# Decoder block: self-attention, cross-attention and a ternary-weight gated feed-forward

A Trainium2 kernel in Tile, and a series of changes to it. Each change is traced through the code, then its result is given.

The kernel keeps the residual stream `x` as 14 tiles of 128 tokens and runs three phases: self-attention over groups of two batches, cross-attention per batch and head pair, and a feed-forward with ternary weights. In the cross-attention loop each turn issues the scores of one unit, the weighted values of the unit before it, a Strassen-like product for coming keys or values in two parts, and the next unit's queries. PE fills seven `mm` buffers (DVE writes the `mx_b` tile among them) and one `ov_c` buffer in PSUM, Activation and DVE empty them, Pool does sums in SBUF, and `nc.sync` issues the loads and stores. `normalise` puts each batch's attention output into the column ring `coT`, from which `project_out` later contracts blocks of 128 tokens. `tc.manual_schedule(engines=ENGINES)` keeps the compute engines in the order of the code, while Tile supplies the waits between instructions and hands a slot on once the old tile's accesses are done.

## The inputs

The reference program's inputs, by name, type and shape:

~~~text
x: float32 [8, 224, 512]
ctx_768: float32 [8, 750, 384]
L0_attn_norm_w: float32 [512]
L0_attn_Wq: float32 [512, 1024]
L0_attn_Wkv: float32 [512, 2048]
L0_attn_Wo: float32 [1024, 512]
L0_attn_q_gamma: float32 [16, 64]
L0_attn_k_gamma: float32 [16, 64]
L0_xattn_Wq: float32 [512, 1024]
L0_xattn_Wk: float32 [384, 1024]
L0_xattn_Wv: float32 [384, 1024]
L0_xattn_Wo: float32 [1024, 512]
L0_xattn_bo: float32 [512]
L0_ffn_w_gate: float32 [2048, 512]
L0_ffn_w_up: float32 [2048, 512]
L0_ffn_w_down: float32 [512, 2048]
~~~

## The kernel

This version passes the check below. Parts that the changes do not touch are left out, as marked.

~~~python
from contextlib import ExitStack
from functools import partial
import concourse.bass as bass
import concourse.tile as tile
from concourse import mybir
from concourse._compat import with_exitstack
from concourse.masks import make_identity
F32 = mybir.dt.float32
BF16 = mybir.dt.bfloat16
AF = mybir.ActivationFunctionType
ALU = mybir.AluOpType
AX = mybir.AxisListType
PSUM = bass.MemoryType.PSUM
ENGINES = {
    mybir.EngineType.PE,
    mybir.EngineType.DVE,
    mybir.EngineType.Activation,
    mybir.EngineType.Pool,
}
B, S, DIM = 8, 224, 512
SC, CD = 750, 384
HEADS, DH = 16, 64
INNER = HEADS * DH
HID = 2048
P = 128
Q32 = 32
KEYS = ((0, P), (P, S - P))
NT = len(KEYS)
NX = B * S // P
KD = DIM // P
KC = CD // P
NPAIR = HEADS // 2
CT = 125
NCT = SC // CT
HALF = SC // 2
RING = 4 * P
NSUM = 5
QH = 4
NCHUNK = 4
CHUNK = DIM * HID // P // NCHUNK
PIECE = 1024
SOFTCLAMP = 50.0
SCALE = DH**-0.5
RMS_EPS = 1.1920928955078125e-07
LN_EPS = 1e-5
CLIP = 1e-5
ROUND = 12582912.0
@with_exitstack
def decoder_block(ctx: ExitStack, tc: tile.TileContext, a: dict, out: bass.AP):
    nc = tc.nc
    const = ctx.enter_context(tc.tile_pool(name="const", bufs=1))
    resid = ctx.enter_context(tc.tile_pool(name="resid", bufs=1))
    wpool = ctx.enter_context(tc.tile_pool(name="weights", bufs=4))
    stat = ctx.enter_context(tc.tile_pool(name="stat", bufs=4))
    x = [resid.tile([P, DIM], F32, name=f"x{i}") for i in range(NX)]
    x_in = a["x"].rearrange("b s d -> (b s) d")
    x_out = out.rearrange("b s d -> (b s) d")
    def load_x(i):
        nc.sync.dma_start(out=x[i], in_=x_in[i * P : (i + 1) * P, :])
    def load_w(name, k, n, part=0):
        w = wpool.tile([P, k, n], F32, tag="w", name=name)
        src = a[name][:, part * n : (part + 1) * n].rearrange("(k p) n -> p k n", p=P)
        for c in range(0, n, 512):
            nc.sync.dma_start(out=w[:, :, c : c + 512], in_=src[:, :, c : c + 512])
        return w
    ws = [wpool.tile([P, KD, INNER], F32, tag="w", name=n) for n in ("wq", "wk", "wv")]
    def load_cols(j, c0, c1):
        name, at = (("attn_Wq", 0), ("attn_Wkv", 0), ("attn_Wkv", INNER))[j]
        src = a[name].rearrange("(k p) n -> p k n", p=P)
        nc.sync.dma_start(out=ws[j][:, :, c0:c1], in_=src[:, :, at + c0 : at + c1])
    norm_w = const.tile([P, KD, 1], F32, name="norm_w")
    nc.sync.dma_start(out=norm_w[:, :, 0], in_=a["norm_w"])
# ... lines 73 to 77 left out
    gam = const.tile([P, 2, NPAIR, 1], F32, name="gam")
# ... lines 79 to 90 left out
    dram = ctx.enter_context(tc.tile_pool(name="dram", bufs=1, space=bass.MemoryType.DRAM))
    room = wpool.tile([P, KD * INNER], F32, tag="w", name="w_room")
    sums_w = dram.tile([P, 2, NPAIR // 2, NSUM, P], F32, name="w_sums")
    def room_load(j):
        src = a[("xattn_Wk", "xattn_Wv")[j]].rearrange("(k p) n -> p k n", p=P)
        nc.sync.dma_start(
            out=room[:, : KC * INNER].rearrange("p (k n) -> p k n", k=KC), in_=src
        )
# ... lines 99 to 123 left out
    def load_wo():
        src = a["attn_Wo"].rearrange("(k p) n -> p k n", p=P)
        nc.sync.dma_start(out=wo, in_=src)
    ident = const.tile([P, P], F32, name="ident")
    make_identity(nc, ident)
    ident16 = const.tile([P, P], BF16, name="ident16")
    nc.vector.tensor_copy(ident16, ident)
    mhalf = const.tile([P, 1], F32, name="mhalf")
    nc.gpsimd.memset(mhalf, -0.5)
    ones = const.tile([P, P], F32, name="ones")
    nc.gpsimd.memset(ones, 1.0)
    gscale = const.tile([P, 2, NPAIR, 1], F32, name="gscale")
    def rsqrt(y, v):
        nc.gpsimd.tensor_tensor(
            y, v, mhalf.to_broadcast([P, v.shape[-1]]), ALU.pow
        )
    def statistics(y, mv, ve):
        st = stat.tile([P, 6], F32, name="ln_st")
        nc.vector.bn_stats(st, y)
        nc.vector.bn_aggr(mv, st)
        nc.vector.tensor_scalar(ve, mv[:, 1:2], LN_EPS, None, ALU.add)
    def layernorm(tiles):
        n = len(tiles)
        mv = stat.tile([P, n, 2], F32, tag=f"ln_mv{n}", name="ln_mv")
        ve = stat.tile([P, n, 1], F32, tag=f"ln_ve{n}", name="ln_ve")
        rs = stat.tile([P, n, 1], F32, tag=f"ln_rs{n}", name="ln_rs")
# ... lines 150 to 152 left out
        def scale():
            for j, i in enumerate(tiles):
                nc.vector.tensor_scalar(
                    x[i], x[i], mv[:, j, 0:1], rs[:, j, :], ALU.subtract, ALU.mult
                )
        return scale
    def pieces(i):
        at = i * P
        while at < (i + 1) * P:
            b = at // S
            n = min((i + 1) * P, (b + 1) * S) - at
            yield b, at - b * S, at - i * P, n
            at += n
    needs = [
        range(-(-S * b // P), -(-S * (b + 1) // P)) for b in range(B)
    ]
    completes = [range(S * b // P, S * (b + 1) // P) for b in range(B)]
    def key_pieces(i):
        for b, c, at, n in pieces(i):
            while n:
                kt = c // P
                row = c % P
                m = min([n, P - row] + [64 if s == 64 else 32 for s in (row, at) if s])
                yield b, kt, row, at, m
                c, at, n = c + m, at + m, n - m
    def project_out(ps, oT, w, i, name, pairs=(0, NPAIR), mm=None):
        if pairs[0] == 0:
            mm = ps.tile([P, DIM], F32, tag="mm", name=name)
        c = i * P % RING
        for k in range(*pairs):
            nc.tensor.matmul(
                mm,
                lhsT=oT[:, k, c : c + P],
                rhs=w[:, k, :],
                start=(k == 0),
                stop=(k == NPAIR - 1),
            )
        return mm
    G = 2 * S
    NG = B // 2
    NS = NG * NPAIR
    NB = S // Q32
    TAIL = G % P
# ... lines 196 to 198 left out
    with tc.tile_pool(name="a_sb", bufs=2) as sb, tc.tile_pool(
        name="a_mm", bufs=3, space=PSUM
    ) as ps_mm, tc.tile_pool(name="a_sc", bufs=2, space=PSUM) as ps_sc, tc.tile_pool(
        name="a_ov", bufs=1, space=PSUM
    ) as ps_ov, tc.manual_schedule(engines=ENGINES):
        xnT = sb.tile([P, KD, 2 * G], F32, name="xnT", bufs=1)
        rms = stat.tile([P, NX], F32, name="rms", bufs=1)
        rms_rs = stat.tile([P, NX], F32, name="rms_rs", bufs=1)
        trs, mms = {}, {}
        xn, qk, sq_qk, inv, v, oT, rcs = {}, {}, {}, {}, {}, {}, {}
        prs = [sb.tile([P, 2, NT, S], F32, name=f"pr{i}", bufs=1) for i in range(2)]
        for pr in prs:
            nc.gpsimd.memset(pr[KEYS[1][1] :, :, 1], 0.0)
        def square(i):
            sq = sb.tile([P, DIM], F32, name="sq_x", bufs=1)
            nc.scalar.activation(sq, x[i], AF.Square, accum_out=rms[:, i : i + 1])
        def rms_norms(i0, i1):
            r = rms[:, i0:i1]
            nc.vector.tensor_scalar(r, r, 1.0 / DIM, RMS_EPS, ALU.mult, ALU.add)
            rsqrt(rms_rs[:, i0:i1], r)
        def scale_x(i, eng=None):
            xn[i] = sb.tile([P, DIM], F32, name="xn")
            rs = rms_rs[:, i : i + 1]
            if eng is None:
                nc.scalar.activation(xn[i], x[i], AF.Identity, scale=rs)
            else:
                eng.tensor_scalar(xn[i], x[i], rs, None, ALU.mult)
        def transpose_xn(i):
            y = xn.pop(i)
            trs[i] = tr = ps_mm.tile([P, KD, P], F32, tag="mm", name="tr_x")
            for k in range(KD):
                nc.tensor.transpose(tr[:, k, :], y[:, k * P : (k + 1) * P], ident)
        def copy_xn(i):
            c = i * P % (2 * G)
            nc.vector.tensor_tensor(
                xnT[:, :, c : c + P], trs.pop(i), norm_w.to_broadcast([P, KD, P]),
                ALU.mult,
            )
        def project_qk(m):
            for w in range(2):
                block_qk(m, w, (0, G))
        def block_qk(m, w, cols):
            g, hp = divmod(m, NPAIR)
            c0, c1 = cols
            if (w, c0) == (0, 0):
                qk[m] = sb.tile([P, 2, G], F32, name="qk", bufs=3)
                sq_qk[m] = sb.tile([P, 2, G], F32, name="sq_qk")
            if c0 == 0:
                mms[w] = ps_mm.tile([P, G], F32, tag="mm", name="mm_qk")
# ... lines 248 to 259 left out
        def head_norms(m):
            quarter = sb.tile([P, 4 * NB], F32, name="nm_q", bufs=1)
# ... lines 262 to 265 left out
            other = sb.tile([P, 4 * NB], F32, name="nm_o", bufs=1)
# ... lines 267 to 273 left out
            inv[m] = sb.tile([P, 2, 2 * NB, 1], F32, name="nm_i")
            rsqrt(inv[m].rearrange("p w b o -> p (w b o)"), quarter)
        def scale_qk(m):
            rb, r = sq_qk.pop(m), inv.pop(m)
            for w in range(2):
                nc.vector.transpose(rb[:, w], r[:, w].to_broadcast([P, 2 * NB, Q32]))
            for w in range(2):
                nc.vector.scalar_tensor_tensor(
                    qk[m][:, w], qk[m][:, w], gscale[:, w, m % NPAIR, :], rb[:, w],
                    ALU.mult, ALU.mult,
                )
        def project_v(i, c):
            mm = ps_mm.tile([P, 512], F32, tag="mm", name="mm_v")
# ... lines 287 to 295 left out
            for b, kt, row, at, n in key_pieces(i):
                if (b, c) not in v:
                    v[b, c] = sb.tile([P, NT, 512], F32, name="v", bufs=6)
                nc.scalar.copy(v[b, c][row : row + n, kt, :], mm[at : at + n, :])
        def self_scores(m):
            qT, kT = qk[m][:, 0], qk[m][:, 1]
            scs = []
            for u in range(2):
                sc = ps_sc.tile([P, 2, 512], F32, name="sc_a")
# ... lines 305 to 326 left out
        def inverse_sums(m):
            quarter = sb.tile([P, 2, 2, NB, NT, P // Q32], F32, name="sm_q", bufs=1)
# ... lines 329 to 340 left out
            tot = sb.tile([Q32, 2, 2, NB], F32, name="sm_t", bufs=1)
# ... lines 342 to 345 left out
            isum = sb.tile([P, 2, 2 * NB, 1], F32, name="sm_i", bufs=1)
# ... lines 347 to 355 left out
            rcs[m] = sb.tile([P, 2, S], F32, name="rc_a", bufs=1)
            for j in range(2):
# ... lines 358 to 361 left out
                )
            yield
        def self_values(m):
            g, hp = divmod(m, NPAIR)
            ov = ps_ov.tile([P, 2, 256], F32, name="ov_a")
            for u in range(2):
                vt, pr = v[2 * g + u, hp // 4], prs[u]
                for kt, (_, n) in enumerate(KEYS):
                    for j in range(2):
                        h0, c = j * DH, (2 * hp + j) % 8 * DH
                        nc.tensor.matmul(
                            ov[h0 : h0 + DH, u, :S],
                            lhsT=vt[:n, kt, c : c + DH],
                            rhs=pr[:n, j, kt, :],
                            start=(kt == 0),
                            stop=(kt == NT - 1),
                        )
            oT[m] = sb.tile([P, 2, S], F32, name="oT", bufs=14)
            nc.vector.tensor_tensor(oT[m], ov[:, :, :S], rcs.pop(m), ALU.mult)
            if g % 2 == 0:
                if hp == 0:
                    tails[g] = sb.tile([P, NPAIR, P], F32, name="oT_tail", bufs=1)
                nc.gpsimd.tensor_copy(tails[g][:, hp, :TAIL], oT[m][:, 1, S - TAIL :])
            else:
                nc.gpsimd.tensor_copy(
                    tails[g - 1][:, hp, TAIL:], oT[m][:, 0, : P - TAIL]
                )
        def self_output(g, i, hp0=0, hp1=NPAIR):
            if hp0 == 0:
                outs[i] = ps_mm.tile([P, DIM], F32, tag="mm", name="mm_o")
            mm = outs[i]
            at = i * P - g * G
            for hp in range(hp0, hp1):
                if at < 0:
                    lhsT = tails[g - 1][:, hp, :]
                else:
                    lhsT = oT[g * NPAIR + hp].rearrange("p u q -> p (u q)")[:, at : at + P]
                nc.tensor.matmul(
                    mm,
                    lhsT=lhsT,
                    rhs=wo[:, hp, :],
                    start=(hp == 0),
                    stop=(hp == NPAIR - 1),
                )
            if hp1 < NPAIR:
                return
            nc.vector.tensor_tensor(x[i], mm, x[i], ALU.add)
            due.append(i)
        ctx_even = xw = None
        CTX = KC * SC + 4 * HALF
        contexts = {}
        def open_context(b, t):
            contexts[b] = (
                t[:, : KC * SC].rearrange("p (k r s) -> p k r s", k=KC, r=2),
                t[:, KC * SC :].rearrange("p (i s) -> p i s", i=4),
            )
        def load_context(b):
            nc.sync.dma_start(
                out=contexts[b][0].rearrange("p k r s -> p k (r s)"),
                in_=a["ctxT"][b].rearrange("(k p) s -> p k s", p=P),
            )
        def sum_context(b, i):
            c, s = contexts[b]
            y, p, q, op = (
                (s[:, 0], c[:, 0, 1], c[:, 1, 1], ALU.add),
                (s[:, 1], s[:, 0], c[:, 0, 0], ALU.subtract),
                (s[:, 2], c[:, 0, 0], c[:, 0, 1], ALU.subtract),
                (s[:, 3], c[:, 1, 0], s[:, 1], ALU.subtract),
            )[i]
            nc.gpsimd.tensor_tensor(y, p, q, op)
        def load_blocks(j, g):
            src = a[("xattn_Wk", "xattn_Wv")[j]].rearrange("(k p) n -> p k n", p=P)
            c = 2 * g * P
            nc.sync.dma_start(out=xw[:, j, 0:KC], in_=src[:, :, c : c + P])
            nc.sync.dma_start(
                out=xw[:, j, KC : KC + 2], in_=src[:, 1:KC, c + P : c + 2 * P]
            )
            nc.sync.dma_start(out=xw[:, j, KC + 2 :], in_=sums_w[:, j, g])
        tails, outs, due, scales = {}, {}, [], []
        for i in range(4):
            square(i)
# ... lines 443 to 470 left out
        for m in range(NS):
# ... lines 472 to 482 left out
            sums = inverse_sums(m)
            next(sums)
            if m + 2 < NS:
                head_norms(m + 2)
            c = 1 - hp // 4
            tiles = opened[g + hp // 4] if g + hp // 4 < NG else ()
            if hp % 4 < len(tiles):
                project_v(tiles[hp % 4], c)
            for _ in sums:
                pass
            for f in scales:
                f()
            scales.clear()
            ahead = opened[g + 1] if g + 1 < NG else ()
            if 2 <= hp < 2 + len(ahead):
                transpose_xn(ahead[hp - 2])
# ... lines 499 to 508 left out
            for _ in range({0: 2, 1: 3, 3: 2, 4: 3}.get(m, 0)):
                next(room_steps[m // 3])
            if m == 1:
                room_load(1)
            if m == 4:
                load_wo()
            if m == NS - 3:
                xroom = wpool.tile([P, KD * INNER], F32, tag="w", name="xw")
                nw = 2 * (KC + 2 + NSUM)
                xw = xroom[:, : nw * P].rearrange("p (j i n) -> p j i n", j=2, n=P)
                xparts = [xroom[:, nw * P + i * 512 : nw * P + (i + 1) * 512] for i in range(3)]
                xwq = wpool.tile([P, KD, INNER], F32, tag="w", name="xattn_Wq")
                ctx_even = wpool.tile([P, CTX], F32, tag="w", name="ctx_even")
                open_context(0, ctx_even)
                load_context(0)
                load_blocks(0, 0)
                nc.sync.dma_start(
# ... lines 526 to 541 left out
    wmean = const.tile([P, 3], F32, name="wmean")
    wscale = const.tile([P, 3], F32, name="wscale")
    parts = const.tile([P, 3, NCHUNK], F32, name="w_parts")
    ternary = [dram.tile([P, NCHUNK, CHUNK], BF16, name=f"tern{i}") for i in range(3)]
    wdeq = const.tile([P, 3], F32, name="wdeq")
    rounder = const.tile([P, 1], F32, name="rounder")
    nc.vector.memset(rounder, ROUND)
    unrounder = const.tile([P, 1], F32, name="unrounder")
    nc.vector.memset(unrounder, -ROUND)
    ln_mv = const.tile([P, NX, 2], F32, name="ln_mvs")
    ln_ve = const.tile([P, NX, 1], F32, name="ln_ves")
    ln_rs = const.tile([P, NX, 1], F32, name="ln_rss")
    x_mx = const.tile([P, NX, 1], F32, name="x_mx")
    x_qs = const.tile([P, NX, 1], F32, name="x_qs")
    x_deq = const.tile([P, NX, 2], F32, name="x_deq")
    quant = ctx.enter_context(tc.tile_pool(name="quant", bufs=1, reuse_waits="tile"))
    xqTs = {}
    def roots(i0, i1):
        rsqrt(ln_rs[:, i0:i1, 0], ln_ve[:, i0:i1, 0])
    def normalise_x(i):
        nc.vector.tensor_scalar(
            x[i], x[i], ln_mv[:, i, 0:1], ln_rs[:, i, :], ALU.subtract, ALU.mult
        )
        nc.vector.tensor_reduce(
            x_mx[:, i, :], x[i], AX.X, ALU.max, apply_absolute_value=True
        )
    def row_scale(qs, mx):
        nc.vector.tensor_scalar(mx, mx, CLIP, None, ALU.max)
        nc.vector.reciprocal(qs, mx)
        nc.vector.tensor_scalar(qs, qs, 127.0, None, ALU.mult)
    def row_scales(i0, i1):
        mx = x_mx[:, i0:i1, 0]
        row_scale(x_qs[:, i0:i1, 0], mx)
        for j in range(2):
            nc.vector.tensor_scalar(
                x_deq[:, i0:i1, j], mx, wdeq[:, j : j + 1], None, ALU.mult
            )
    def quantise_x(i):
        r = quant.tile([P, DIM], F32, name="xq_r")
        nc.scalar.activation(r, x[i], AF.Identity, bias=rounder, scale=x_qs[:, i, :])
        q = quant.tile([P, DIM], BF16, name="xq_q")
        nc.scalar.activation(q, r, AF.Identity, bias=unrounder)
        xqTs[i] = quant.tile([P, KD, P], BF16, name="xqT", bufs=3)
        nc.sync.dma_start_transpose(out=xqTs[i], in_=q)
    with tc.tile_pool(name="c_sb", bufs=2, reuse_waits="tile") as sb, tc.tile_pool(
        name="c_mm", bufs=7, space=PSUM, reuse_waits="tile"
    ) as ps_mm, tc.tile_pool(
        name="c_ov", bufs=1, space=PSUM, reuse_waits="tile"
    ) as ps_ov, tc.manual_schedule(engines=ENGINES):
        ctx_odd = sb.tile([P, CTX], F32, name="ctx_odd", bufs=1)
        for b in range(1, B):
            open_context(b, (ctx_even, ctx_odd)[b % 2])
        xwo = load_w("xattn_Wo", INNER // P, DIM)
        load_context(1)
        bo = sb.tile([P, DIM], F32, name="bo", bufs=1)
        nc.sync.dma_start(out=bo, in_=a["xattn_bo"].partition_broadcast(P))
        stage = sb.tile([P, 2, CHUNK], F32, name="w_stage", bufs=1)
        oT = sb.tile([P, NPAIR, RING], F32, name="coT", bufs=1)
        mx = sb.tile([P, 2, S], F32, name="cmx", bufs=1)
        nc.vector.memset(mx, -3.0e38)
        csm = sb.tile([P, 2, S], F32, name="csm", bufs=1)
        nc.vector.memset(csm, 0.0)
        xT = {}
        def stage_chunk(i, c, s):
            name = ("w_gateT", "w_upT", "w_downT")[i]
            kk = (HID // P if i == 2 else KD) // NCHUNK
            nc.sync.dma_start(
                out=stage[:, s, :].rearrange("p (k n) -> p k n", k=kk),
                in_=a[name].rearrange("(k p) n -> p k n", p=P)[:, c * kk : (c + 1) * kk, :],
            )
        def weight_sum(i, c, s):
            nc.scalar.activation(
                stage[:, s, :], stage[:, s, :], AF.Abs, accum_out=parts[:, i, c : c + 1]
            )
        def weight_means():
            tot = ps_mm.tile([P, 3, NCHUNK], F32, tag="mm", name="w_tot")
            nc.tensor.matmul(
                tot.rearrange("p i c -> p (i c)"),
                lhsT=ones,
                rhs=parts.rearrange("p i c -> p (i c)"),
                start=True,
                stop=True,
            )
            nc.vector.tensor_reduce(wmean, tot, AX.X, ALU.add)
            nc.vector.tensor_scalar(
                wmean, wmean, 1.0 / (DIM * HID), CLIP, ALU.mult, ALU.max
            )
            nc.vector.reciprocal(wscale, wmean)
            nc.vector.tensor_scalar(wdeq, wmean, 1.0 / 127.0, None, ALU.mult)
        def weight_round(i, c, s, h):
            piece = stage[:, s, h * PIECE : (h + 1) * PIECE]
            nc.scalar.activation(
                piece, piece, AF.Identity, bias=rounder, scale=wscale[:, i : i + 1]
            )
            return lambda: nc.vector.tensor_scalar(
                piece, piece, ROUND - 1.0, ROUND + 1.0, ALU.max, ALU.min
            )
        def weight_store(i, c, s, h):
            piece = stage[:, s, h * PIECE : (h + 1) * PIECE]
            w = sb.tile([P, PIECE], BF16, name="w_t", bufs=1)
            nc.scalar.activation(w, piece, AF.Identity, bias=unrounder)
            nc.sync.dma_start(
                out=ternary[i][:, c, h * PIECE : (h + 1) * PIECE], in_=w
            )
        def load_ternary(i, k, n):
            w = wpool.tile([P, k, n], BF16, tag="w", name=f"ternary{i}")
            nc.sync.dma_start(
                out=w.rearrange("p k n -> p (k n)"),
                in_=ternary[i].rearrange("p c n -> p (c n)"),
            )
            return w
        def weight_steps():
            chunks = [(i, c) for i in range(3) for c in range(NCHUNK)]
            stage_chunk(*chunks[0], 0)
            for n, (i, c) in enumerate(chunks):
                yield
                if n + 1 < len(chunks):
                    stage_chunk(*chunks[n + 1], (n + 1) % 2)
                acts.append(partial(weight_sum, i, c, n % 2))
            yield
            stage_chunk(*chunks[0], 0)
            weight_means()
            before = None
            for n, (i, c) in enumerate(chunks):
                for h in range(CHUNK // PIECE):
                    yield
                    if before:
                        weight_store(*before)
                    if h == 0 and n + 1 < len(chunks):
                        stage_chunk(*chunks[n + 1], (n + 1) % 2)
                    before = (i, c, n % 2, h)
                    acts.append(lambda at=before: late.append(weight_round(*at)))
            yield
            weight_store(*before)
        def transpose_x(b):
            for i in needs[b]:
                tr = ps_mm.tile([P, KD, P], F32, tag="mm", name="tr_x1")
                for k in range(KD):
                    nc.tensor.transpose(
                        tr[:, k, :], x[i][:, k * P : (k + 1) * P], ident
                    )
                for pb, c, at, n in pieces(i):
                    if pb not in xT:
                        xT[pb] = sb.tile([P, KD, S], F32, name="xT")
                    nc.scalar.copy(xT[pb][:, :, c : c + n], tr[:, :, at : at + n])
        VN = QH * DH
        def half_products(b, j, product, dest):
            (a11, a21), (a12, a22), (a13, a23) = (
                [contexts[b][0][:, k, r] for r in range(2)] for k in range(KC)
            )
            s1, s2, s3, s4 = (contexts[b][1][:, i] for i in range(4))
            b11, b21, b31, b22, b32, t1, t2, t3, t4n, dif = (
                xw[:, j, i] for i in range(KC + 2 + NSUM)
            )
            c11, c12, c21, c22 = (dest(r, c) for r in range(2) for c in range(2))
            like = lambda t: shaped(t, j)
            m1, u2, u4 = (like(t) for t in xparts)
            acc = [
                like(ps_mm.tile([P, 512], F32, tag="mm", name=f"{'kv'[j]}_{n}"))
                for n in ("x", "z", "w")
            ]
            x_, z_, w_ = acc
            product(x_, a11, b11, True)
            nc.scalar.copy(m1, x_)
            product(z_, a12, b21, True)
            product(z_, a13, b31, False)
            nc.scalar.copy(c11, z_)
            product(x_, s2, t2, False)
            nc.scalar.copy(u2, x_)
            product(w_, s3, t3, True)
            product(w_, a23, b32, False)
            nc.scalar.copy(c22, w_)
            product(x_, s1, t1, False)
            nc.scalar.copy(u4, x_)
            nc.gpsimd.tensor_tensor(c11, c11, m1, ALU.add)
            nc.gpsimd.tensor_tensor(c22, c22, u4, ALU.add)
            yield
            product(w_, a22, t4n, False)
            product(w_, a23, dif, False)
            nc.vector.tensor_tensor(c21, w_, u2, ALU.add)
            product(x_, s4, b22, False)
            product(x_, a13, b32, False)
            nc.scalar.copy(c12, x_)
            yield
        def shaped(t, j):
            if j == 0:
                return t[:, :HALF]
            return t[:CT, : NCT // 2 * P].rearrange("p (t n) -> p t n", n=P)
        def key_product(mm, c, w, start):
            nc.tensor.matmul(
                mm, lhsT=w, rhs=c, start=start, stop=True, skip_group_check=True
            )
        def value_product(mm, c, w, start):
            for t in range(NCT // 2):
                nc.tensor.matmul(
                    mm[:, t, :], lhsT=c[:, t * CT : (t + 1) * CT], rhs=w,
                    start=start and t == 0, stop=True, skip_group_check=True,
                )
        def queries(xT, hp):
            qT = sb.tile([P, S], F32, name="cqT")
            mm = ps_mm.tile([P, S], F32, tag="mm", name="mm_q")
            for k in range(KD):
                nc.tensor.matmul(
                    mm,
                    lhsT=xwq[:, k, hp * P : (hp + 1) * P],
                    rhs=xT[:, k, :],
                    start=(k == 0),
                    stop=(k == KD - 1),
                )
            nc.scalar.activation(qT, mm, AF.Identity, scale=SCALE)
            return qT
        def scores(kT, qT):
            pT = sb.tile([CT, 2, NCT, S], F32, name="cpT")
            m2 = sb.tile([CT, 2, 2, S], F32, name="cm2", bufs=1)
            for c2 in range(NCT // 2):
                sc = [
                    ps_mm.tile([CT, 2, S], F32, tag="mm", name=f"sc_c{j}")
                    for j in range(2)
                ]
                for i in range(2):
                    ct = 2 * c2 + i
                    for j in range(2):
                        h0 = j * DH
                        nc.tensor.matmul(
                            sc[j][:, i, :],
                            lhsT=kT[h0 : h0 + DH, ct * CT : (ct + 1) * CT],
# ... lines 768 to 782 left out
        def across(first, last):
            kinds = slice(1 if last else 0, 1 if first else 2)
            quarter = sb.tile([P, 2, 2 * NB], F32, name="mx_r", bufs=1)
# ... lines 786 to 790 left out
            side = sb.tile([Q32, 2, 2 * NB, P // Q32], F32, name="mx_s", bufs=1)
# ... lines 792 to 795 left out
            res = sb.tile([P, 4, NB, 1], F32, name="mx_n")
# ... lines 797 to 801 left out
            if not first:
                tot = sb.tile([Q32, 2, NB], F32, name="mx_t", bufs=1)
# ... lines 804 to 818 left out
        def negated_maxima(res):
            nm = ps_mm.tile([P, 2, S], F32, tag="mm", name="mx_b")
            nc.vector.transpose(
                nm.rearrange("p j q -> p (j q)"),
                res[:, 1:3].rearrange("p j b o -> p (j b) o").to_broadcast([P, 2 * NB, Q32]),
            )
            return nm
        def exponentials(pT, nm):
            psum = csm[:CT]
            for j in range(2):
                nc.vector.tensor_tensor(
                    pT[:, j],
                    pT[:, j],
                    nm[:CT, j]
                    .rearrange("p (o q) -> p o q", o=1)
                    .to_broadcast([CT, NCT, S]),
                    ALU.add,
                )
                nc.scalar.activation(pT[:, j], pT[:, j], AF.Exp)
                half = sb.tile([CT, NCT // 2, S], F32, name="csh", bufs=1)
                nc.gpsimd.tensor_tensor(half, pT[:, j, 0:3], pT[:, j, 3:6], ALU.add)
                nc.gpsimd.tensor_tensor(psum[:, j], half[:, 0], half[:, 1], ALU.add)
                nc.gpsimd.tensor_tensor(psum[:, j], psum[:, j], half[:, 2], ALU.add)
        def weighted(hp, pT, v):
            ov = ps_ov.tile([P, S], F32, name="ov_c")
            for ct in range(NCT):
                for j in range(2):
                    h0, hq = j * DH, (2 * hp + j) % QH
                    nc.tensor.matmul(
                        ov[h0 : h0 + DH, :],
                        lhsT=v[:, ct, hq * DH : (hq + 1) * DH],
                        rhs=pT[:, j, ct, :],
                        start=(ct == 0),
                        stop=(ct == NCT - 1),
                    )
            return ov
        def normalise(b, hp, ov, res):
            rc = sb.tile([P, S], F32, name="rc_c", bufs=1)
            for j in range(2):
                half = slice(j * DH, (j + 1) * DH)
                nc.vector.transpose(
                    rc[half], res[half, 3 * j].to_broadcast([DH, NB, Q32])
                )
            c = b * S % RING
            n = min(S, RING - c)
            for at, q, m in ((c, 0, n), (0, n, S - n)):
                if m:
                    nc.vector.tensor_tensor(
                        oT[:, hp, at : at + m], ov[:, q : q + m], rc[:, q : q + m], ALU.mult
                    )
        def cross_project(i, k0, k1):
            outs[i] = project_out(
                ps_mm, oT, xwo, i, "mm_co", (k0, k1), outs.get(i)
            )
        def cross_add(i):
            nc.gpsimd.tensor_tensor(x[i], x[i], bo, ALU.add)
            nc.vector.tensor_tensor(x[i], outs.pop(i), x[i], ALU.add)
            statistics(x[i], ln_mv[:, i, :], ln_ve[:, i, :])
        def cross_finish(i):
            cross_project(i, 0, NPAIR)
            cross_add(i)
# ... lines 880 to 891 left out
        def turn_products(n):
            if n % 2:
                d = (n + 1) // 2
                if d >= len(units) // 2:
                    return iter(())
                kT = sb.tile([P, 2, SC], F32, name="ckT", bufs=1)
                for i in range(2):
                    kq[n + 1 + i] = kT[:, i]
                return half_products(
                    units[n + 1][0], 0, key_product,
                    lambda r, c: kT[:, c, r * HALF : (r + 1) * HALF],
                )
            v = vs[n // 2] = sb.tile([CT, NCT, VN], F32, name="cv", bufs=1)
            return half_products(
                units[n][0], 1, value_product,
                lambda r, c: v[
                    :, r * NCT // 2 : (r + 1) * NCT // 2, c * P : (c + 1) * P
                ],
            )
        VN = QH * DH
        END_U = len(units) - 1
        qTs = {}
        transpose_x(0)
        for n in range(-1, len(units)):
            if n >= 0:
                b, hp = units[n]
                pT = scores(kq.pop(n), qTs.pop(n))
                res = across(n == 0, False)
                nm = negated_maxima(res)
                norm = norm_at.get(n)
                if hp != NPAIR - 2 and (norm is None or norm[0] is not roots):
                    next(steps, None)
            if n >= 1:
                ov = weighted(units[n - 1][1], got, vs[(n - 1) // 2])
            products = turn_products(n)
            next(products, None)
            for f in acts:
                f()
            acts.clear()
            if n < END_U:
                nb, nhp = units[n + 1]
                qTs[n + 1] = queries(xT[nb], nhp)
            if n >= 0:
                exponentials(pT, nm)
                got = pT
                if hp == NPAIR - 2 and b + 1 < B:
                    transpose_x(b + 1)
            for _ in products:
                pass
            if n >= 1:
                normalise(*units[n - 1], ov, res)
            if n < END_U - 1:
                d = (n + 1) // 2 + 1
                if d < len(units) // 2:
                    load_blocks((n + 1) % 2, d % (NPAIR // 2))
            if n >= 0:
                if hp == NPAIR - 2 and b + 2 < B:
                    load_context(b + 2)
                if 2 <= hp < 6 and b + 1 < B:
                    sum_context(b + 1, hp - 2)
            for f in late:
                f()
            late.clear()
            if n >= 0 and norm is not None:
                norm[0](*norm[1:])
            if n >= 1 and units[n - 1][1] == NPAIR - 1:
                spare.extend(i for i in completes[units[n - 1][0]] if i != NX - 3)
            if spare:
                cross_finish(spare.pop(0))
            if n == END_U - 1:
                wg = load_ternary(0, KD, HID)
                wu = load_ternary(1, KD, HID)
                wd = load_ternary(2, HID // P, DIM)
        cross_finish(NX - 3)
        cross_project(NX - 2, 0, NPAIR - 1)
        ov = weighted(units[END_U][1], got, vs[END_U // 2])
        normalise(*units[END_U], ov, across(False, True))
        cross_project(NX - 1, 0, NPAIR - 1)
        for i in (NX - 2, NX - 1):
            cross_project(i, NPAIR - 1, NPAIR)
            cross_add(i)
    with tc.tile_pool(name="f_sb", bufs=2, reuse_waits="tile") as sb, tc.tile_pool(
        name="f_mm", bufs=6, space=PSUM, reuse_waits="tile"
    ) as ps_mm, tc.tile_pool(
        name="f_dn", bufs=2, space=PSUM, reuse_waits="tile"
    ) as ps_dn, tc.manual_schedule(engines=ENGINES):
        hs, mhs, hqs, dns, deqs = {}, {}, {}, {}, {}
        NC = HID // 512
        END = NX - 1
        def gate_up(i, c):
            if c == 0:
                hs[i] = sb.tile([P, HID], F32, name="h")
                mhs[i] = stat.tile([P, NC], F32, name="mh_c")
            cols = slice(c * 512, (c + 1) * 512)
            acc = []
            for w in (wg, wu):
                mm = ps_mm.tile([P, 512], F32, tag="mm", name="mm_f")
# ... lines 989 to 997 left out
            gate = sb.tile([P, 512], F32, name="gate", bufs=3)
# ... lines 999 to 1007 left out
        def scale_h(i):
            mh = stat.tile([P, 1], F32, name="mh")
            nc.vector.tensor_reduce(
                mh, mhs[i] if i == END else hs[i], AX.X, ALU.max,
                apply_absolute_value=True,
            )
            qs = stat.tile([P, 1], F32, name="qs")
            row_scale(qs, mh)
            deq = stat.tile([P, 1], F32, name="deq2", bufs=6)
            nc.vector.tensor_scalar(deq, wdeq[:, 2:3], mh, None, ALU.mult)
            deqs[i] = qs, deq
        HALF_H = HID // 2
        def round_h(i):
            h, (qs, _) = hs[i], deqs[i]
            q = hqs[i] = sb.tile([P, HID], BF16, name="hq_q")
# ... lines 1023 to 1032 left out
        def quantise_h(i):
            h, q = hs.pop(i), hqs[i]
            nc.vector.tensor_scalar(
                q[:, HALF_H:], h[:, HALF_H:], ROUND, 127.0, ALU.subtract, ALU.min
            )
            hqT = sb.tile([P, HID // P, P], BF16, name="hqT", bufs=4)
            nc.sync.dma_start_transpose(out=hqT, in_=q)
            hqs[i] = hqT
        def quantise_end():
            h, (qs, _) = hs[END], deqs[END]
            q = hqs[END] = sb.tile([P, HID], BF16, name="hq_q")
# ... lines 1044 to 1053 left out
        def transpose_end():
            q = hqs[END]
            hqs[END] = hqT = sb.tile([P, HID // P, P], BF16, name="hqT", bufs=4)
            for g in range(2):
                tr = ps_mm.tile([P, 8, P], BF16, tag="mm", name="tr_hq")
                for j in range(8):
                    k = 8 * g + j
                    nc.tensor.transpose(tr[:, j, :], q[:, k * P : (k + 1) * P], ident16)
                nc.scalar.copy(hqT[:, 8 * g : 8 * g + 8, :], tr)
        def contract(i):
            hqT = hqs.pop(i)
            dns[i] = ps_dn.tile([P, DIM], F32, name="dn")
            for k in range(HID // P):
                nc.tensor.matmul(
                    dns[i],
                    lhsT=hqT[:, k, :],
                    rhs=wd[:, k, :],
                    start=(k == 0),
                    stop=(k == HID // P - 1),
                )
        groups = ((0, 6), (6, 9), (9, 12), (12, END), (END, NX))
        ready = []
        def add(i):
            _, deq = deqs.pop(i)
            nc.vector.scalar_tensor_tensor(
                x[i], dns.pop(i), deq, x[i], ALU.mult, ALU.add
            )
            statistics(x[i], ln_mv[:, i, :], ln_ve[:, i, :])
            for i0, i1 in groups:
                if i == i1 - 1:
                    roots(i0, i1)
                    ready.extend(range(i0, i1))
        def store(eng, n):
            for i in ready[:n]:
                eng.tensor_scalar(
                    x[i], x[i], ln_mv[:, i, 0:1], ln_rs[:, i, :], ALU.subtract, ALU.mult
                )
                nc.sync.dma_start(out=x_out[i * P : (i + 1) * P, :], in_=x[i])
            del ready[:n]
        LAG = 3
# ... lines 1094 to 1128 left out
):
# ... lines 1130 to 1132 left out
    def by_partition(v):
        return np.asarray(v).reshape(-1, P).T
# ... lines 1135 to 1154 left out
    aps = {
        n: nc.dram_tensor(n, v.shape, mybir.dt.from_np(v.dtype), kind="ExternalInput").ap()
        for n, v in arrays.items()
    }
    out = nc.dram_tensor("out", (B, S, DIM), F32, kind="ExternalOutput").ap()
# ... lines 1160 to 1164 left out
~~~

## The check

Each version is built for the chip and then run in the instruction-level simulator with its race detector on. The run must end, and the outputs must be finite and agree with the reference within bounds. A version can fail by a data race (a PSUM bank conflict among them), a semaphore race, a deadlock, NaN or inf, wrong values, a read of memory that it has not written, or a refusal by the build. The simulator fills memory that was never written with NaN and refuses most reads of bytes that still belong to an earlier tile. Tile gives a tile its slot at its first write; tiles of one tag take their slots in the order in which the code first writes them, while other ready work may be reordered; a deadlock over slots is found when the kernel is built.

## Change 1, to the kernel above

~~~diff
--- before.py
+++ after.py
@@ -178,15 +178,18 @@
     def project_out(ps, oT, w, i, name, pairs=(0, NPAIR), mm=None):
         if pairs[0] == 0:
             mm = ps.tile([P, DIM], F32, tag="mm", name=name)
-        c = i * P % RING
+        c = i * P % (2 * S)
+        n = min(P, 2 * S - c)
         for k in range(*pairs):
-            nc.tensor.matmul(
-                mm,
-                lhsT=oT[:, k, c : c + P],
-                rhs=w[:, k, :],
-                start=(k == 0),
-                stop=(k == NPAIR - 1),
-            )
+            for at, row, m in ((c, 0, n), (0, n, P - n)):
+                if m:
+                    nc.tensor.matmul(
+                        mm[row : row + m, :],
+                        lhsT=oT[:, k, at : at + m],
+                        rhs=w[:, k, :],
+                        start=(k == 0),
+                        stop=(k == NPAIR - 1),
+                    )
         return mm
     G = 2 * S
     NG = B // 2
~~~

The change makes `project_out` index `oT` modulo `2 * S` instead of `RING` and splits a block that wraps into two matmuls on row ranges of `mm`. Two things are to be checked: whether the columns `project_out` reads for block `i` are those where `normalise` wrote that block's rows in `coT`, and whether each split matmul starts and accumulates only its own rows of `mm`.

`normalise` still places batch `b` from `c = b * S % RING`, with `RING` 512. For batch 2 that is column 448 with `n` 64: tokens 448 to 511 go to columns 448 to 511, and tokens 512 to 671 to columns 0 to 159. `project_out` now takes `i * P % (2 * S)`. Block 3 gives `c` 384 and `n` 64. Its first half, columns 384 to 447, is right: batch 1 was written from 224 to 447. Its second half reads columns 0 to 63, where tokens 512 to 575 lie, and adds them to the rows of tokens 448 to 511. Block 4 reads from column 64, while its tokens begin at column 0, and no later block agrees either.

The split itself is sound. Only blocks 3 and 10 wrap, both at 64, so the matmuls write rows 0 to 63 and 64 to 127. The Trainium skill's PSUM page limits a clearing start to the quadrants written, and these are disjoint. From token 448 on, `x` receives other tokens' attention output.

Verdict: it gives wrong values.

Result: the version gave wrong values.

~~~text
output 0 (8, 224, 512): relative error 4.593e-01 (under 2e-2 is asked for); farthest at (4, 158, 57): 2.0273501873016357 for -1.0672751665115356
~~~

## Change 2, to the kernel above

~~~diff
--- before.py
+++ after.py
@@ -33,7 +33,6 @@
 CT = 125
 NCT = SC // CT
 HALF = SC // 2
-RING = 4 * P
 NSUM = 5
 QH = 4
 NCHUNK = 4
@@ -178,15 +177,18 @@
     def project_out(ps, oT, w, i, name, pairs=(0, NPAIR), mm=None):
         if pairs[0] == 0:
             mm = ps.tile([P, DIM], F32, tag="mm", name=name)
-        c = i * P % RING
+        c = i * P % (2 * S)
+        n = min(P, 2 * S - c)
         for k in range(*pairs):
-            nc.tensor.matmul(
-                mm,
-                lhsT=oT[:, k, c : c + P],
-                rhs=w[:, k, :],
-                start=(k == 0),
-                stop=(k == NPAIR - 1),
-            )
+            for at, row, m in ((c, 0, n), (0, n, P - n)):
+                if m:
+                    nc.tensor.matmul(
+                        mm[row : row + m, :],
+                        lhsT=oT[:, k, at : at + m],
+                        rhs=w[:, k, :],
+                        start=(k == 0),
+                        stop=(k == NPAIR - 1),
+                    )
         return mm
     G = 2 * S
     NG = B // 2
@@ -380,29 +382,27 @@
             nc.vector.tensor_tensor(oT[m], ov[:, :, :S], rcs.pop(m), ALU.mult)
             if g % 2 == 0:
                 if hp == 0:
-                    tails[g] = sb.tile([P, NPAIR, P], F32, name="oT_tail", bufs=1)
-                nc.gpsimd.tensor_copy(tails[g][:, hp, :TAIL], oT[m][:, 1, S - TAIL :])
-            else:
-                nc.gpsimd.tensor_copy(
-                    tails[g - 1][:, hp, TAIL:], oT[m][:, 0, : P - TAIL]
-                )
+                    tails[g] = sb.tile([P, NPAIR, TAIL], F32, name="oT_tail", bufs=1)
+                nc.gpsimd.tensor_copy(tails[g][:, hp, :], oT[m][:, 1, S - TAIL :])
         def self_output(g, i, hp0=0, hp1=NPAIR):
             if hp0 == 0:
                 outs[i] = ps_mm.tile([P, DIM], F32, tag="mm", name="mm_o")
             mm = outs[i]
             at = i * P - g * G
             for hp in range(hp0, hp1):
+                o = oT[g * NPAIR + hp].rearrange("p u q -> p (u q)")
                 if at < 0:
-                    lhsT = tails[g - 1][:, hp, :]
+                    parts = ((0, tails[g - 1][:, hp, :]), (TAIL, o[:, : P - TAIL]))
                 else:
-                    lhsT = oT[g * NPAIR + hp].rearrange("p u q -> p (u q)")[:, at : at + P]
-                nc.tensor.matmul(
-                    mm,
-                    lhsT=lhsT,
-                    rhs=wo[:, hp, :],
-                    start=(hp == 0),
-                    stop=(hp == NPAIR - 1),
-                )
+                    parts = ((0, o[:, at : at + P]),)
+                for row, lhsT in parts:
+                    nc.tensor.matmul(
+                        mm[row : row + lhsT.shape[-1], :],
+                        lhsT=lhsT,
+                        rhs=wo[:, hp, :],
+                        start=(hp == 0),
+                        stop=(hp == NPAIR - 1),
+                    )
             if hp1 < NPAIR:
                 return
             nc.vector.tensor_tensor(x[i], mm, x[i], ALU.add)
@@ -513,10 +513,7 @@
             if m == 4:
                 load_wo()
             if m == NS - 3:
-                xroom = wpool.tile([P, KD * INNER], F32, tag="w", name="xw")
-                nw = 2 * (KC + 2 + NSUM)
-                xw = xroom[:, : nw * P].rearrange("p (j i n) -> p j i n", j=2, n=P)
-                xparts = [xroom[:, nw * P + i * 512 : nw * P + (i + 1) * 512] for i in range(3)]
+                xw = wpool.tile([P, 2, KC + 2 + NSUM, P], F32, tag="w", name="xw")
                 xwq = wpool.tile([P, KD, INNER], F32, tag="w", name="xattn_Wq")
                 ctx_even = wpool.tile([P, CTX], F32, tag="w", name="ctx_even")
                 open_context(0, ctx_even)
@@ -596,7 +593,7 @@
         bo = sb.tile([P, DIM], F32, name="bo", bufs=1)
         nc.sync.dma_start(out=bo, in_=a["xattn_bo"].partition_broadcast(P))
         stage = sb.tile([P, 2, CHUNK], F32, name="w_stage", bufs=1)
-        oT = sb.tile([P, NPAIR, RING], F32, name="coT", bufs=1)
+        oT = sb.tile([P, NPAIR, 2 * S], F32, name="coT", bufs=1)
         mx = sb.tile([P, 2, S], F32, name="cmx", bufs=1)
         nc.vector.memset(mx, -3.0e38)
         csm = sb.tile([P, 2, S], F32, name="csm", bufs=1)
@@ -694,8 +691,9 @@
                 xw[:, j, i] for i in range(KC + 2 + NSUM)
             )
             c11, c12, c21, c22 = (dest(r, c) for r in range(2) for c in range(2))
+            part = lambda name: sb.tile([P, HALF + 9], F32, name=name, bufs=1)
             like = lambda t: shaped(t, j)
-            m1, u2, u4 = (like(t) for t in xparts)
+            m1, u2, u4 = (like(part(n)) for n in ("cm1", "cu2", "cu4"))
             acc = [
                 like(ps_mm.tile([P, 512], F32, tag="mm", name=f"{'kv'[j]}_{n}"))
                 for n in ("x", "z", "w")
@@ -859,13 +857,8 @@
                 nc.vector.transpose(
                     rc[half], res[half, 3 * j].to_broadcast([DH, NB, Q32])
                 )
-            c = b * S % RING
-            n = min(S, RING - c)
-            for at, q, m in ((c, 0, n), (0, n, S - n)):
-                if m:
-                    nc.vector.tensor_tensor(
-                        oT[:, hp, at : at + m], ov[:, q : q + m], rc[:, q : q + m], ALU.mult
-                    )
+            c = b % 2 * S
+            nc.vector.tensor_tensor(oT[:, hp, c : c + S], ov, rc, ALU.mult)
         def cross_project(i, k0, k1):
             outs[i] = project_out(
                 ps_mm, oT, xwo, i, "mm_co", (k0, k1), outs.get(i)
~~~

The change shrinks `coT` to `2 * S` columns and `oT_tail` to `TAIL`, splits straddling blocks into two matmuls, and moves `m1`, `u2` and `u4` into tiles of `sb`. Two things are to be checked: whether `project_out` reads each `coT` column before `normalise` overwrites it for batch `b + 2`, and whether the paired matmuls start and accumulate only their own rows of `mm`.

`normalise` puts batch `b` at `b % 2 * S`, and `project_out` reads token `t` at `t % 448`, the same column. Batch `b`'s columns are first overwritten by `normalise` for pair 0 of batch `b + 2`, called in that batch's pair 1 turn. Batch `b` tokens outside the blocks of `completes[b]` can lie only in the first block of `completes[b + 1]`; `cross_finish(spare.pop(0))` reads it one turn earlier, right after pair 7 of `b + 1`. A second block starts beyond `S * (b + 1)` and holds batch `b + 1` alone. Blocks 11 to 13 follow the loop, with no batch 8 to overwrite them.

Only blocks 3 and 10 wrap, with `n` 64, and `TAIL` is 64 too. Every pair of matmuls therefore writes rows 0 to 63 and 64 to 127. The Trainium skill's PSUM page clears written-bits per bank and written quadrant, so neither start touches the other half's sum. The added `oT` reads in `self_output` are of tiles that the group's unsplit blocks read on PE as well.

`m1`, `u2` and `u4` have one buffer each; `for _ in products:` issues the last of their reads before the next `half_products` writes them.

Verdict: it passes the check.

Result: the version passed the check.

## Change 3, on top of change 2

~~~diff
--- before.py
+++ after.py
@@ -719,6 +719,7 @@
             nc.vector.tensor_tensor(c21, w_, u2, ALU.add)
             product(x_, s4, b22, False)
             product(x_, a13, b32, False)
+            yield
             nc.scalar.copy(c12, x_)
             yield
         def shaped(t, j):
@@ -914,6 +915,8 @@
                 norm = norm_at.get(n)
                 if hp != NPAIR - 2 and (norm is None or norm[0] is not roots):
                     next(steps, None)
+                if hp == NPAIR - 2 and b + 1 < B:
+                    transpose_x(b + 1)
             if n >= 1:
                 ov = weighted(units[n - 1][1], got, vs[(n - 1) // 2])
             products = turn_products(n)
@@ -927,10 +930,7 @@
             if n >= 0:
                 exponentials(pT, nm)
                 got = pT
-                if hp == NPAIR - 2 and b + 1 < B:
-                    transpose_x(b + 1)
-            for _ in products:
-                pass
+            next(products, None)
             if n >= 1:
                 normalise(*units[n - 1], ov, res)
             if n < END_U - 1:
~~~

The change adds a `yield` before the copy into `c12` in `half_products`, replaces the draining loop over `products` with one `next`, and moves `transpose_x(b + 1)` ahead of `weighted`. Two things are to be checked: whether the copy into `c12` is issued for every `ckT` and `cv` tile, and whether each `xT` tile written in the moved call has a slot whose `queries` reads were issued earlier.

`half_products` now has three yields: after the first part, before `nc.scalar.copy(c12, x_)`, and at its end. A turn calls `next(products, None)` twice and then rebinds `products`, so each generator is dropped at the second yield. The copy into `c12` is issued for no tile, and that quarter of every `ckT` and `cv` stays unwritten. This is a fault, but one that shows only when the simulator reads the quarter; the build comes before.

The build meets the moved call. After `transpose_x(0)` the two `xT` slots belong to batches 0 and 1. At batch 0, pair 6, block 3 brings 64 tokens of batch 2, and `xT[2]` needs the slot of `xT[0]`, which pair 7's `queries` later in the turn must still read.

Both engines run in code order under `tc.manual_schedule(engines=ENGINES)`. Activation waits at the copy into `xT[2]`, ahead of `nc.scalar.copy(m1, x_)`. PE waits for that copy at `product(x_, s2, t2, False)`, ahead of pair 7's matmuls. Each holds what the other needs, so slots deadlock.

Verdict: it deadlocks.

Result: the version deadlocked.

~~~text
DeadlockException: Deadlock detected!
Tile xT_4257 (needed by I-4258, InstTensorCopy from kernel.py::683) is waiting for a slot of tag 'xT' (without tag= or offset=, a tile's tag is its name) of pool 'c_sb' (bufs=2); all of that tag's slots are held by xT_3406, xT_3414.
If the tiles on a line above must be live at the same time, raise bufs= for their tag or give some of them another tag.
  line 1153, in kernel: with tile.TileContext(nc) as tc:
~~~

## Change 4, to the kernel above

~~~diff
--- before.py
+++ after.py
@@ -380,29 +380,27 @@
             nc.vector.tensor_tensor(oT[m], ov[:, :, :S], rcs.pop(m), ALU.mult)
             if g % 2 == 0:
                 if hp == 0:
-                    tails[g] = sb.tile([P, NPAIR, P], F32, name="oT_tail", bufs=1)
-                nc.gpsimd.tensor_copy(tails[g][:, hp, :TAIL], oT[m][:, 1, S - TAIL :])
-            else:
-                nc.gpsimd.tensor_copy(
-                    tails[g - 1][:, hp, TAIL:], oT[m][:, 0, : P - TAIL]
-                )
+                    tails[g] = sb.tile([P, NPAIR, TAIL], F32, name="oT_tail", bufs=1)
+                nc.gpsimd.tensor_copy(tails[g][:, hp, :], oT[m][:, 1, S - TAIL :])
         def self_output(g, i, hp0=0, hp1=NPAIR):
             if hp0 == 0:
                 outs[i] = ps_mm.tile([P, DIM], F32, tag="mm", name="mm_o")
             mm = outs[i]
             at = i * P - g * G
             for hp in range(hp0, hp1):
+                o = oT[g * NPAIR + hp].rearrange("p u q -> p (u q)")
                 if at < 0:
-                    lhsT = tails[g - 1][:, hp, :]
+                    parts = ((0, tails[g - 1][:, hp, :]), (TAIL, o[:, : P - TAIL]))
                 else:
-                    lhsT = oT[g * NPAIR + hp].rearrange("p u q -> p (u q)")[:, at : at + P]
-                nc.tensor.matmul(
-                    mm,
-                    lhsT=lhsT,
-                    rhs=wo[:, hp, :],
-                    start=(hp == 0),
-                    stop=(hp == NPAIR - 1),
-                )
+                    parts = ((0, o[:, at : at + P]),)
+                for row, lhsT in parts:
+                    nc.tensor.matmul(
+                        mm[row : row + lhsT.shape[-1], :],
+                        lhsT=lhsT,
+                        rhs=wo[:, hp, :],
+                        start=(hp == 0),
+                        stop=(hp == NPAIR - 1),
+                    )
             if hp1 < NPAIR:
                 return
             nc.vector.tensor_tensor(x[i], mm, x[i], ALU.add)
~~~

The change keeps only the `TAIL` columns in `oT_tail` and has `self_output` form a straddling block from two matmuls, one on `tails[g - 1]` and one on `oT`. Two things are to be checked: whether the two matmuls start and accumulate only their own rows of `mm`, and whether the 14 `oT` buffers suffice with the straddling block's reads of `oT[g * NPAIR + hp]` added.

`G` is 448, so `at` is negative only for block 3 of group 1 and block 10 of group 3, where it is -64. `TAIL` and `P - TAIL` are both 64: the tail matmul writes rows 0 to 63 of `mm`, the `oT` matmul rows 64 to 127. Both start at `hp == 0`. The Trainium skill's PSUM page says that a clearing start covers the bank in the quadrants written, and that groups in different quadrants are independent. Each half keeps its own sum.

For the buffers, `oT[m]` takes the slot of `oT[m - 14]`. Group 1 owns `oT[8]` to `oT[15]`, and the first to be replaced is `oT[8]`, by `oT[22]`. The single `oT_tail` slot already imposes an earlier wait: `tails[2]` is first written in `self_values(16)`, after block 3's reads of `tails[0]`. The new reads stand in the same loop, each directly after its tail read, so the later slot waits add no circle. Group 3's `oT[24]` to `oT[31]` are never replaced, as `NS` is 32.

Verdict: it passes the check.

Result: the version passed the check.

## Change 5, on top of change 2

~~~diff
--- before.py
+++ after.py
@@ -924,6 +924,7 @@
             if n < END_U:
                 nb, nhp = units[n + 1]
                 qTs[n + 1] = queries(xT[nb], nhp)
+            next(products, None)
             if n >= 0:
                 exponentials(pT, nm)
                 got = pT
~~~

The change adds a `next(products, None)` after `queries`, so the second part of `half_products` is issued before `exponentials`. Two things are to be checked: whether the seven `ps_mm` buffers serve the accumulators and `mm_q` in this order while `nm` waits for `exponentials`, and whether the writes of `c21` and `c12` follow every read of the earlier tile in the single `ckT` and `cv` slots.

At the added line only `nm` and the accumulators `x_` and `w_` have accesses still to be issued; the Activation reads that empty `z_` and `mm_q` stand above it. The second part of `half_products` opens no PSUM tile. `product(w_, a22, t4n, False)` waits for the copy into `c22`, and `product(x_, s4, b22, False)` for the copy into `u4`; both were issued in the first part. `c21` goes out on DVE and `c12` on Activation, and neither reads `nm`. `exponentials` behind them can therefore always be reached, and it frees `nm`.

A new `ckT` or `cv` gets its slot at its first write, in the first part. The old `ckT`'s last reader is `scores(kq.pop(n), qTs.pop(n))` at the top of the odd turn; the old `cv`'s is `weighted` in the even turn. Both precede `turn_products(n)`. `c21` and `c12` land in the tile that already owns the slot, and its readers come in the next turn. `load_blocks` and `sum_context` still follow the operands' reads, and the final loop only exhausts the generator.

Verdict: it passes the check.

Result: the version passed the check.
